# A change to a kernel

A Trainium2 kernel in raw Bass. Each change is traced through the code before it is run; then its result is given, and at the end why.

## The inputs

From the reference program:

~~~python
kernel_name = 'mk_gnn_ffn_d1_gnn_r8_2e3fff'
~~~

The reference program's inputs, by name, type and shape:

~~~text
x: float32 [3125, 1024]
src: int32 [50000]
dst: int32 [50000]
L0_gnn_W: float32 [1024, 1024]
L0_gnn_att_src: float32 [4, 256]
L0_gnn_att_dst: float32 [4, 256]
L0_gnn_bias: float32 [1024]
L0_ffn_weight: float32 [1024, 1024]
L0_ffn_bias: float32 [1024]
~~~

## The kernel

This version passes the check below. Parts that the changes do not touch are left out, as marked.

~~~python
import concourse.bass as bass
from concourse import mybir
from contextlib import ExitStack
F32 = mybir.dt.float32
BF16 = mybir.dt.bfloat16
I32 = mybir.dt.int32
ALU = mybir.AluOpType
ACT = mybir.ActivationFunctionType
AX = mybir.AxisListType
P = 128
N = 3125
D = 1024
# ... lines 13 to 16 left out
TILES = -(-N // P)
NP = TILES * P
LAST_ROWS = N - (TILES - 1) * P
# ... lines 20 to 40 left out
QB = D // QBLOCK
# ... lines 42 to 46 left out
class Chain:
    def __init__(self, eng, sem):
        self.eng, self.sem, self.base, self.n = eng, sem, 0, 0
    def mark(self, ins):
        ins.then_inc(self.sem, 1)
        self.n += 1
        return self.base + self.n
    def until(self, count):
        self.eng.wait_ge(self.sem, count)
    def link(self, ins):
        self.until(self.mark(ins))
# ... lines 58 to 70 left out
def block_scales(nc, chain, src, scale, inv):
    chain.link(nc.vector.tensor_reduce(out=scale, in_=blocks(src), axis=AX.X, op=ALU.max, apply_absolute_value=True))
    chain.link(nc.vector.tensor_scalar(scale, scale, 1.0 / QMAX, 1e-30, ALU.mult, ALU.max))
    return nc.vector.reciprocal(inv, scale)
# ... lines 75 to 77 left out
    chain.link(nc.vector.scalar_tensor_tensor(out=y, in0=step, scalar=6.0625, in1=y, op0=ALU.mult, op1=ALU.subtract))
# ... lines 79 to 82 left out
def power_scale(nc, chain, largest, low, scale, inverse, top):
    chain.link(nc.vector.tensor_scalar(low, largest, 2.0 ** -100, None, ALU.max))
    chain.link(nc.vector.tensor_scalar(low.bitcast(I32), low.bitcast(I32), EXPONENT, None, ALU.bitwise_and))
    chain.link(nc.vector.tensor_scalar(scale.bitcast(I32), low.bitcast(I32), -1.0, float((254 + top) << 23), ALU.mult, ALU.add))
    chain.link(nc.vector.tensor_scalar(inverse.bitcast(I32), low.bitcast(I32), float(-(top << 23)), None, ALU.add))
def inverse_root(nc, chain, root, value, out, tmp):
    chain.link(nc.vector.reciprocal(out, root))
    chain.link(nc.vector.tensor_scalar(tmp, out, out, value, ALU.mult, ALU.mult))
    chain.link(nc.vector.tensor_scalar(tmp, tmp, -0.5, 1.5, ALU.mult, ALU.add))
    chain.link(nc.vector.tensor_tensor(out=out, in0=out, in1=tmp, op=ALU.mult))
STAT_LINKS = 2
ROOT_LINKS = 4
def program(nc, x, src, dst, W, att_src, att_dst, gnn_bias, ffn_w, ffn_bias, out, upto=4):
    d_xnT = nc.dram_tensor("d_xnT", (TILES, P, D), F32, kind="Internal").ap()
    d_xp = nc.dram_tensor("d_xp", (NP, 2 * D), F16, kind="Internal").ap()
# ... lines 98 to 112 left out
        def sem(name):
            return ctx.enter_context(nc.semaphore(name))
        return sb, ps, sem
    with whole:
        sb, ps, sem = maker(whole)
# ... lines 118 to 150 left out
        if upto >= 3:
            back = ExitStack()
            with back:
                sb, ps, sem = maker(back)
                acc = sb("acc", [P, TILES, D])
# ... lines 156 to 159 left out
def normalise(nc, maker, g):
# ... lines 161 to 165 left out
    with ctx:
        sb, ps, sem = maker(ctx)
# ... lines 168 to 231 left out
        def _(sp):
            for a, vec in enumerate((att_src, att_dst)):
                sp.dma_start(att_row[a * KC:(a + 1) * KC, :], vec.rearrange("h (u c) -> (h u) c", c=P)).then_inc(att_in, 16)
            def load(t, j, n=P):
                sp.wait_ge(xn_ready, t + 1)
                sp.dma_start(xt[j][0:n, :], x[bass.ds(t * P, n), :]).then_inc(x_in[j], 16)
            sp.wait_ge(pads_set, 2)
            cut = (P - 1) * EC
            for tile, vec in ((dst1, dst), (src1, src)):
                sp.dma_start(tile[0:P - 1, 0:EC], vec[0:cut].rearrange("(p c) -> p c", c=EC)).then_inc(edges_in, 16)
                sp.dma_start(tile[P - 1:P, 0:E - cut], vec[cut:E].unsqueeze(0)).then_inc(edges_in, 16)
            sp.dma_start(dfirst[:, :], dst[0:(ET - 1) * SUB * P + 1:SUB * P].unsqueeze(0),
                         allow_slow_non_contiguous=True).then_inc(edges_in, 16)
            for c in range(KC):
                sp.dma_start(w[:, c, :], W[c * P:(c + 1) * P, :]).then_inc(w_in[c], 16)
                if c % 2:
                    load(c // 2, c // 2)
            def store(t, j):
                sp.wait_ge(xnT_ready, t + 1)
                sp.dma_start(g["d_xnT"][bass.ds(t, 1), :, :].rearrange("o p n -> (o p) n"),
                             xnT[j][:, :, :].rearrange("p c n -> p (c n)")).then_inc(xnT_out[j], 16)
            with sp.Fori(0, TURNS - 1) as i:
                for j in range(XS):
                    load(XS * i + j + XS, j)
                    store(XS * i + j, j % 2)
            load(TILES - 1, 0, LAST_ROWS)
            sp.dma_start(g["wf"][:, :, :], g["ffn_w"].rearrange("(c p) n -> p c n", p=P)).then_inc(g["wf_in"], 16)
            for t in range(TILES - 1 - XS, TILES):
                store(t, t % 2)
            sp.wait_ge(xnT_out[0], 16 * (TILES // 2 + 1))
            sp.wait_ge(xnT_out[1], 16 * (TILES // 2))
# ... lines 263 to 277 left out
        def _(dve):
# ... lines 279 to 291 left out
            def stat(t, j, n):
# ... lines 293 to 297 left out
                nc.vector.tensor_scalar(mv[j % 2][:, 1:2], mv[j % 2][:, 1:2], EPS, None, ALU.add).then_inc(var_ready, 1)
# ... lines 299 to 327 left out
            def turn(i, j):
# ... lines 329 to 334 left out
                guess = own.mark(nc.vector.reciprocal(rstd[s][:, :], std[s][:, :]))
                both = own.mark(nc.vector.bn_stats(stats[:, 1, :], xt[to][:, 512:1024]))
                own.until(guess)
                square = own.mark(nc.vector.tensor_scalar(newton[:, :], rstd[s][:, :], rstd[s][:, :], mv[s][:, 1:2], ALU.mult, ALU.mult))
                own.until(square)
                factor = own.mark(nc.vector.tensor_scalar(newton[:, :], newton[:, :], -0.5, 1.5, ALU.mult, ALU.add))
                own.until(both)
                dve.sem_inc(dve_turn, 1)
                moments = own.mark(nc.vector.bn_aggr(mv_to[:, :], stats[:, :, :].rearrange("p a b -> p (a b)")))
                own.until(factor)
                better = own.mark(nc.vector.tensor_tensor(out=rstd[s][:, :], in0=rstd[s][:, :], in1=newton[:, :], op=ALU.mult))
                own.until(moments)
                nc.vector.tensor_scalar(mv_to[:, 1:2], mv_to[:, 1:2], EPS, None, ALU.add).then_inc(var_ready, 1)
                own.until(better)
# ... lines 349 to 360 left out
        def _(act):
# ... lines 362 to 364 left out
            def norm(t, j):
                act.wait_ge(rstd_ready, t + 1)
                act.wait_ge(tr_done, t + 1)
                nc.scalar.activation(xn[j % 2][:, :], xt[j][:, :], ACT.Identity, bias=shift[j % 2][:, :],
                                     scale=rstd[j % 2][:, :]).then_inc(xn_ready, 1)
            def tile(t, s, n):
# ... lines 371 to 374 left out
                nc.scalar.activation(xnT[s][:, :, :].rearrange("p c n -> p (c n)"), tr_ps[s][:, :],
                                     ACT.Copy).then_inc(xnT_ready, 1)
            def keep(t, s):
                act.wait_ge(lg_done, t + 1 + SLOTS)
                nc.scalar.activation(logitsT[:, bass.ds(t, 1), :].rearrange("v o n -> v (o n)"), lg_ps[s][0:2 * HEADS, 0:P],
                                     ACT.Copy).then_inc(lg_kept, 1)
            def keep_wa(c):
                act.wait_ge(wa_done, c + 1)
                nc.scalar.activation(waT[:, c * P:(c + 1) * P], lg_ps[c % 2][0:2 * HEADS, 0:P], ACT.Copy).then_inc(waT_kept, 1)
            for c in range(KC):
# ... lines 385 to 387 left out
                nc.scalar.activation(wT[c % 2][:, :], tr_ps[c % 2][:, :], ACT.Copy).then_inc(wT_kept, 1)
# ... lines 389 to 394 left out
            nc.scalar.activation(wa[:, :, :].rearrange("p c v -> p (c v)"), small_ps[:, 0:KC * 2 * HEADS], ACT.Copy).then_inc(wa_kept, 1)
# ... lines 396 to 414 left out
            nc.scalar.activation(logits[:, :, :].rearrange("p t v -> p (t v)"), small_ps[:, 0:TILES * 2 * HEADS],
                                 ACT.Copy).then_inc(logits_kept, 1)
# ... lines 417 to 496 left out
def project(nc, maker, g):
# ... lines 498 to 508 left out
    with ctx:
        sb, ps, sem = maker(ctx)
# ... lines 511 to 515 left out
        scale = sb("q_scale", [P, QB])
# ... lines 517 to 519 left out
        low = sb("low", [P, 2])
# ... lines 521 to 624 left out
        def _(sp):
            def load(t, j):
                sp.wait_ge(xp_done, t + 1)
                sp.dma_start(xnT[j][:, :, :].rearrange("p c n -> p (c n)"),
                             d_xnT[bass.ds(t, 1), :, :].rearrange("o p n -> (o p) n")).then_inc(xnT_in[j], 16)
            def store(t, j):
                sp.wait_ge(xp_low, t + 1 + 3)
                sp.dma_start(d_xp[bass.ds(t * P, P), :], xp[j][:, :, :].rearrange("p a n -> p (a n)")).then_inc(xp_out[j], 16)
                sp.dma_start(d_own[bass.ds(t * P, P), :], own_row[j][:, :]).then_inc(xp_out[j], 16)
            sp.dma_start(bias8[:, :], gnn_bias.rearrange("(p c) -> p c", c=KC)).then_inc(bias8_in, 16)
            sp.dma_start(bias_row, gnn_bias.unsqueeze(0)).then_inc(bias_row_in, 16)
            for t in range(3):
                load(t, t)
            with sp.Fori(0, KC - 1) as i:
                for j in range(3):
                    load(3 * i + j + 3, j)
                    store(3 * i + j, j)
            load(TILES - 1, 0)
            for t in range(TILES - 4, TILES):
                store(t, t % 3)
            sp.wait_ge(segmax_ready, 1)
            sp.dma_start(d_segmax.rearrange("(p c) h -> p (c h)", c=EC),
                         segmax[:, :, :].rearrange("p c h -> p (c h)")).then_inc(segmax_out, 16)
            for j in range(3):
                sp.wait_ge(xp_out[j], 32 * len(range(j, TILES, 3)))
        @block.gpsimd
        def _(pool):
# ... lines 652 to 693 left out
            nc.gpsimd.tensor_tensor(out=edge, in0=edge, in1=head[:, :, HEADS:2 * HEADS], op=ALU.add).then_inc(edge_ready, 1)
# ... lines 695 to 704 left out
        def _(dve):
# ... lines 706 to 721 left out
            power_scale(nc, own, g_ps[:, 2 * P:2 * P + 1], low[:, 0:1], xp_scale[:, :], xp_inverse[:, :], 4)
            power_scale(nc, own, g_ps[:, 2 * P + 1:2 * P + 2], low[:, 1:2], wd_scale[:, :], wd_inverse[:, :], 13)
# ... lines 724 to 728 left out
            own.link(nc.vector.tensor_tensor_scan(cinc[:, :], count[:, :], zero_t[:, :], 0.0, ALU.add, ALU.add))
# ... lines 730 to 733 left out
            nc.vector.tensor_tensor(out=tf[:, :], in0=tf[:, :], in1=irow[:, :], op=ALU.add).then_inc(tf_ready, 1)
# ... lines 735 to 737 left out
            own.link(nc.vector.scalar_tensor_tensor(out=startf[:, :], in0=has[:, :], scalar=-float(2 * EP), in1=startf[:, :],
                                                    op0=ALU.mult, op1=ALU.add))
            own.link(nc.vector.tensor_scalar(startf[:, :], startf[:, :], float(2 * EP), None, ALU.add))
            own.link(nc.vector.tensor_scalar(lastf[:, :], g_ps[:, 0:TILES], -1.0, 0.0, ALU.add, ALU.max))
            nc.vector.tensor_copy(start_i[:, :], startf[:, :])
            own.link(nc.vector.tensor_copy(last_i[:, :], lastf[:, :]))
            own.link(nc.vector.tensor_scalar(has[:, :], has[:, :], -1.0, BIG, ALU.add, ALU.mult))
            dve.wait_ge(stair_done, 1)
            for c in range(CH):
                own.link(nc.vector.tensor_scalar(tmp[:, 0:ET], g_ps[:, 512:512 + ET], kcol[:, c:c + 1], None, ALU.is_le))
                own.link(nc.vector.tensor_reduce(out=etile[:, c:c + 1], in_=tmp[:, 0:ET], axis=AX.X, op=ALU.add))
            nc.vector.sem_inc(plan_read, 1)
            own.link(nc.vector.tensor_scalar(etile[:, :], etile[:, :], -1.0, 0.0, ALU.add, ALU.max))
# ... lines 751 to 758 left out
            own.link(nc.vector.tensor_scalar(fence, same[:, :], -1.0, BIG, ALU.add, ALU.mult))
# ... lines 760 to 766 left out
            def turn(o):
                row = wf[:, bass.ds(o, 1), :].rearrange("p o n -> p (o n)")
                own.link(block_scales(nc, own, row, scale[:, :], inv[:, :]))
# ... lines 770 to 772 left out
                nc.vector.tensor_tensor(out=blocks(wq[:, :]), in0=blocks(wq[:, :]), in1=spread(scale[:, :]),
# ... lines 774 to 794 left out
            for v in range(2 * HEADS):
                last = nc.vector.tensor_tensor_scan(head[:, :, v], same[:, :], head[:, :, v], 0.0, ALU.mult, ALU.add)
# ... lines 797 to 802 left out
            def forward(start):
                for h in range(HEADS):
                    last = nc.vector.tensor_tensor_scan(segmax[:, :, h], fence, edge[:, :, h], start(h), ALU.add, ALU.max)
                own.link(last)
            def backward(start):
                for h in range(HEADS):
                    run = segmax[:, :, h][:, ::-1]
                    last = nc.vector.tensor_tensor_scan(run, last_fence[:, ::-1], run, start(h), ALU.add, ALU.max)
# ... lines 811 to 827 left out
            own.link(nc.vector.tensor_scalar(whole[:, :], whole[:, :], -1.0, BIG, ALU.add, ALU.mult))
            own.link(nc.vector.tensor_scalar(joins[:, :], joins[:, :], -1.0, BIG, ALU.add, ALU.mult))
# ... lines 830 to 832 left out
            nc.vector.tensor_tensor_scan(carry[:, :], carry[:, :], erow[:, 0, :], -BIG, ALU.add, ALU.max)
            own.link(nc.vector.tensor_tensor_scan(back_carry[:, ::-1], back_carry[:, ::-1], erow[:, 3, :][:, ::-1], -BIG,
                                                  ALU.add, ALU.max))
            nc.vector.memset(cin[:, 0, 0:1], -BIG)
            nc.vector.memset(cin[:, 1, P - 1:P], -BIG)
            nc.vector.tensor_tensor(out=cin[:, 0, 1:P], in0=carry[:, 0:P - 1], in1=joins[:, 1:P], op=ALU.add)
            nc.vector.tensor_tensor(out=cin[:, 1, 0:P - 1], in0=back_carry[:, 1:P], in1=joins[:, 1:P], op=ALU.add).then_inc(cin_ready, 1)
# ... lines 840 to 845 left out
            own.link(nc.vector.tensor_tensor(out=most_edge, in0=most_edge, in1=head[:, :, HEADS:2 * HEADS], op=ALU.add))
# ... lines 847 to 854 left out
            own.link(nc.vector.scalar_tensor_tensor(out=far, in0=dstT, scalar=-float(P - 1), in1=dstT, op0=ALU.add, op1=ALU.mult))
            own.link(nc.vector.tensor_scalar(far, far, 0.0, float(FAR), ALU.is_gt, ALU.mult))
            nc.vector.tensor_tensor(out=by_sub(srcT), in0=kept_steps(xp_ps[0][:, 0:SUB * KCOLS]), in1=by_sub(far), op=ALU.add)
# ... lines 858 to 865 left out
            own.link(nc.vector.tensor_tensor(out=nself_v, in0=node_src, in1=node_dst, op=ALU.add))
            own.link(nc.vector.scalar_tensor_tensor(out=nself_v, in0=nself_v, scalar=SLOPE, in1=nself_v, op0=ALU.mult, op1=ALU.max))
            dve.wait_ge(nmax_in, 16 * TILES)
            own.link(nc.vector.tensor_tensor(out=nmax_v, in0=nmax_v, in1=has[:, :].unsqueeze(2).to_broadcast([P, TILES, HEADS]),
                                             op=ALU.add))
            own.link(nc.vector.tensor_tensor(out=nmax_v, in0=nmax_v, in1=node_src, op=ALU.max))
            own.link(nc.vector.tensor_tensor(out=nmax_v, in0=nmax_v, in1=node_dst, op=ALU.add))
# ... lines 873 to 875 left out
        def _(act):
            act.sem_inc(xp_kept, 3)
            def keep(t, j, n):
# ... lines 879 to 881 left out
                nc.scalar.activation(own_row[j][:, :], xp_ps[j][:, :], ACT.Copy)
                nc.scalar.activation(xp[j][:, 0, :], xp_ps[j][:, :], ACT.Copy, scale=xp_scale[:, :]).then_inc(xp_kept, 1)
            def keep_w(o):
                act.wait_ge(wtr_done, o + 1 + 1)
                nc.scalar.activation(wdT[:, :, 0, bass.ds(o * P, P)], g_ps[:, :].rearrange("p (c n) -> p c n", n=P),
                                     ACT.Copy, scale=wd_scale[:, :]).then_inc(wd_high, 1)
# ... lines 888 to 902 left out
            for h in range(HEADS):
                half = slice((h % 2) * SUB * KCOLS, (h % 2 + 1) * SUB * KCOLS)
                last = nc.scalar.activation(by_sub(numT[:, h, :]), kept_steps(xp_ps[1 + h // 2][:, half]), ACT.Copy, scale=NUM_SCALE)
            last.then_inc(num_high, 1)
            act.wait_ge(num_low, 1)
            nc.scalar.activation(numT[:, :, :], numT16[:, :, 0:HEADS, 0].rearrange("p k h -> p h k"), ACT.Copy)
# ... lines 909 to 971 left out
def aggregate(nc, maker, g):
    tables, srcT, dstT, numT, numT16, tile_row, acc, zsum, d_xp = (
        g[k] for k in ("tables", "srcT", "dstT", "numT", "numT16", "tile_row", "acc", "zsum", "d_xp"))
# ... lines 975 to 980 left out
    with ctx:
        sb, ps, sem = maker(ctx)
# ... lines 983 to 997 left out
        mm_done = sem("mm_done")
# ... lines 999 to 1006 left out
        def _(pool):
# ... lines 1008 to 1019 left out
            for k in range(TURN, STEPS):
                pool.wait_ge(mm_done, SUB * (k + 1))
                gather(k % TURN, lambda u: srcT[:, u * KT + k:u * KT + k + 1])
                if k < EARLY:
                    nc.gpsimd.memset(acc[:, k, :], 0.0).then_inc(cleared, 1)
        @block.vector
        def _(dve):
            def one_hots(k, j):
                dve.wait_ge(mm_done, SUB * (k + 1))
# ... lines 1029 to 1031 left out
            def weights(k, j, s):
                for u in range(SUB):
                    dve.wait_ge(hot_ready, SUB * k + u + 1)
                    dve.wait_ge(mm_done, SUB * (k + 1) + u + 1)
# ... lines 1036 to 1048 left out
            nc.vector.memset(acc[:, EARLY:TILES, :], 0.0)
            nc.vector.memset(acc[:, 0:TURN, :], 0.0).then_inc(ends_cleared, 1)
            dve.wait_ge(ends_cleared, 1)
            def turn(k, j, early=False, last=False):
# ... lines 1053 to 1059 left out
                dve.wait_ge(mm_done, SUB * (k + 1 + TURN))
                dve.wait_ge(added, k + SB)
                dve.wait_ge(z_added, k + 2)
                s_acc = acc[:, bass.ds(t, 1), :].rearrange("p o n -> p (o n)")
                z_acc = zsum[:, bass.ds(t, 1), :].rearrange("p o n -> p (o n)")
                nc.vector.tensor_tensor(out=z_acc, in0=z_ps[j % 2][:, 0:V], in1=z_acc, op=ALU.add).then_inc(z_added, 1)
                nc.vector.tensor_tensor(out=s_acc, in0=sum_ps[j % SB][:, :], in1=s_acc, op=ALU.add).then_inc(added, 1)
# ... lines 1067 to 1075 left out
        def _(act):
            def weights(k, j):
                for u in range(SUB):
                    act.wait_ge(hot_ready, SUB * k + u + 1)
                    act.wait_ge(mm_done, SUB * (k + 1) + u + 1)
                    for h in range(HEADS):
                        last = nc.scalar.activation(wgt[j % WB][u][:, h, :], hot[j % TURN][u][:, :], ACT.Copy,
                                                    scale=col(numT[:, h, :], u, k))
# ... lines 1084 to 1090 left out
        def _(pe):
            pe.sem_inc(mm_done, SUB * TURN)
            pe.sem_inc(added, SB)
            pe.sem_inc(z_added, 2)
            def step(k, j, n):
                s, z, x, w = j % SB, j % 2, xg[j % TURN], wgt[j % WB]
                pe.wait_ge(arrived[j % TURN], n)
                pe.wait_ge(added, k + 1)
                for u in range(SUB):
                    pe.wait_ge(high_ready, SUB * k + u + 1)
                    pe.wait_ge(low_ready, SUB * k + u + 1)
                    for h in range(HEADS):
                        for n, (a, b) in enumerate(((0, 0), (0, 1), (1, 0))):
                            last = nc.tensor.matmul(
                                sum_ps[s][:, h * C:(h + 1) * C], w[u][:, a * HEADS + h, :],
                                x[u][:, b, h * C:(h + 1) * C],
                                start=(u == 0 and h % 2 == 0 and n == 0), stop=(u == SUB - 1 and h % 2 == 1 and n == 2),
                                skip_group_check=True)
                    if u == 0:
                        last.then_inc(mm_done, 1)
                pe.wait_ge(z_added, k + 1)
                for u in range(SUB):
                    last = nc.tensor.matmul(z_ps[z][:, 0:V], hot[j % TURN][u][:, :],
                                            numT16[:, bass.ds(u * KT + k, 1), :, 0].rearrange("p o v -> p (o v)"),
                                            start=(u == 0), stop=(u == SUB - 1))
                last.then_inc(mm_done, 1)
            per = ROUND // TURN
            with pe.Fori(0, ROUNDS) as i:
                for j in range(ROUND):
                    step(ROUND * i + j, j, 16 * SUB * (per * i + j // TURN + 1))
            for j in range(TURN):
                step(ROUNDS * ROUND + j, j, 16 * SUB * (ROUNDS * per + 1))
def finish(nc, maker, g):
    x, ffn_bias, out, d_own = (g[k] for k in ("x", "ffn_bias", "out", "d_own"))
    ident, self_num, wdT, acc, zsum, tables = (g[k] for k in ("ident", "self_num", "wdT", "acc", "zsum", "tables"))
    xp_inverse, wd_scale, wd_inverse = g["xp_inverse"], g["wd_scale"], g["wd_inverse"]
    LAST = TILES - 1
    XN = 3
    ctx = ExitStack()
    with ctx:
        sb, ps, sem = maker(ctx)
        xn = [tables[:, j * D:(j + 1) * D] for j in range(XN)]
        xqT = [tables[:, j * D:(j + 1) * D].bitcast(F16).rearrange("p (v c n) -> p v c n", v=2, c=KC) for j in range(XN, XN + 2)]
        step = sb("fstep", [P, D])[:, :]
        z32 = sb("z32", [P, TILES, HEADS])
        inv_z = sb("inv_z", [P, TILES, HEADS])
        acc_w = sb("acc_w", [P, TILES, HEADS])
        self_w = sb("self_w", [P, TILES, HEADS])
        out_scale = sb("out_scale", [P, 1])
        xr = [sb(f"xr{j}", [P, D]) for j in range(2)]
        own_row = [sb(f"own_row{j}", [P, D]) for j in range(2)]
        lin = [sb(f"lin{j}", [P, D]) for j in range(2)]
        bias_f = sb("bias_f", [1, D])
        bias_part = [sb(f"bias_part{j}", [1, D], BF16) for j in range(3)]
        bias3 = sb("bias3", [3, D], BF16)
        ones3 = sb("ones3", [3, P], BF16)
        stats = sb("fstats", [P, 2, 6])
        mv = [sb(f"fmv{j}", [P, 2]) for j in range(2)]
        std = [sb(f"fstd{j}", [P, 1]) for j in range(2)]
        rstd = [sb(f"frstd{j}", [P, 1]) for j in range(2)]
        shift = [sb(f"fshift{j}", [P, 1]) for j in range(2)]
        newton = sb("fnewton", [P, 1])
        scale = [sb(f"fscale{j}", [P, QB]) for j in range(XN)]
        inv = [sb(f"finv{j}", [P, QB]) for j in range(2)]
        tr_ps = [ps(f"ftr_ps{j}", [P, D]) for j in range(2)]
        mm_ps = [ps(f"fmm_ps{j}", [P, D]) for j in range(2)]
        bias_in = sem("bias_in")
        parts_ready = sem("parts_ready")
        bias3_in = sem("bias3_in")
        x_in = [sem(f"fx_in{j}") for j in range(2)]
        own_in = [sem(f"own_in{j}") for j in range(2)]
        ratios_ready = sem("ratios_ready")
        own_scaled = sem("own_scaled")
        x1_ready = sem("x1_ready")
        var_ready = sem("fvar_ready")
        std_ready = sem("fstd_ready")
        rstd_ready = sem("frstd_ready")
        xn_ready = sem("fxn_ready")
        scales_ready = sem("scales_ready")
        y_ready = sem("y_ready")
        grid_ready = sem("grid_ready")
        xq_ready = sem("xq_ready")
        tr_done = sem("ftr_done")
# ... lines 1174 to 1180 stand in the diff
        rows = lambda t: P if t < LAST else LAST_ROWS
        @block.sync
        def _(sp):
            def load(t):
                if t >= 2:
                    sp.wait_ge(x1_ready, t - 1)
# ... lines 1187 to 1208 stand in the diff
                pool.wait_ge(scales_ready, t + 1)
                nc.gpsimd.tensor_tensor(out=blocks(xn[t % XN]), in0=blocks(xn[t % XN]), in1=spread(inv[t % 2][:, :]),
                                        op=ALU.mult).then_inc(y_ready, 1)
            def rescale(t):
# ... lines 1213 to 1223 stand in the diff
            own.link(nc.vector.tensor_tensor(out=z32[:, :, :], in0=zsum[:, :, 0:HEADS], in1=zsum[:, :, HEADS:2 * HEADS], op=ALU.add))
            own.link(nc.vector.scalar_tensor_tensor(out=z32[:, :, :], in0=z32[:, :, :], scalar=1.0 / NUM_SCALE,
                                                    in1=self_num[:, :, :], op0=ALU.mult, op1=ALU.add))
            own.link(nc.vector.reciprocal(inv_z[:, :, :], z32[:, :, :]))
            nc.vector.tensor_scalar(acc_w[:, :, :], inv_z[:, :, :], xp_inverse[:, :], 1.0 / NUM_SCALE, ALU.mult, ALU.mult)
            nc.vector.tensor_scalar(out_scale[:, :], wd_inverse[:, :], 1.0 / ROW_SCALE, None, ALU.mult)
            nc.vector.memset(ones3[:, :], 1.0)
            own.link(nc.vector.tensor_tensor(out=self_w[:, :, :], in0=self_num[:, :, :], in1=inv_z[:, :, :], op=ALU.mult))
            dve.sem_inc(ratios_ready, 1)
            def mix(t, heads=range(HEADS)):
                dve.wait_ge(own_scaled, t + 1)
                for h in heads:
                    cols = slice(h * C, (h + 1) * C)
                    last = nc.vector.scalar_tensor_tensor(
                        out=acc[:, t, cols], in0=acc[:, t, cols], scalar=acc_w[:, t, h:h + 1],
                        in1=own_row[t % 2][:, cols], op0=ALU.mult, op1=ALU.add)
                return last
            def x1(t):
                dve.wait_ge(x_in[t % 2], 16 * (t // 2 + 1))
                nc.vector.scalar_tensor_tensor(out=acc[:, t, :], in0=acc[:, t, :], scalar=0.0, in1=xr[t % 2][:, :], op0=ALU.max,
                                               op1=ALU.add).then_inc(x1_ready, 1)
            def moments(t):
                dve.wait_ge(x1_ready, t + 1)
                nc.vector.bn_stats(stats[:, 0, :], acc[:, t, 0:512])
                own.link(nc.vector.bn_stats(stats[:, 1, :], acc[:, t, 512:1024]))
                own.link(nc.vector.bn_aggr(mv[t % 2][:, :], stats[:, :, :].rearrange("p a b -> p (a b)")))
                nc.vector.tensor_scalar(mv[t % 2][:, 1:2], mv[t % 2][:, 1:2], EPS, None, ALU.add).then_inc(var_ready, 1)
            def root(t):
                s = t % 2
                dve.wait_ge(std_ready, t + 1)
                inverse_root(nc, own, std[s][:, :], mv[s][:, 1:2], rstd[s][:, :], newton[:, :])
                nc.vector.scalar_tensor_tensor(out=shift[s][:, :], in0=mv[s][:, 0:1], scalar=-1.0, in1=rstd[s][:, :],
                                               op0=ALU.mult, op1=ALU.mult).then_inc(rstd_ready, 1)
            def largest(t):
                dve.wait_ge(xn_ready, t + 1)
                if t >= XN:
                    dve.wait_ge(xq_ready, t - XN + 1)
                return own.mark(nc.vector.tensor_reduce(out=scale[t % XN][:, :], in_=blocks(xn[t % XN]), axis=AX.X, op=ALU.max,
                                                        apply_absolute_value=True))
            def bounded(t):
                return own.mark(nc.vector.tensor_scalar(scale[t % XN][:, :], scale[t % XN][:, :], 1.0 / QMAX, 1e-30, ALU.mult, ALU.max))
            def inverse(t):
                nc.vector.reciprocal(inv[t % 2][:, :], scale[t % XN][:, :]).then_inc(scales_ready, 1)
            def scales_and_mix(t, m):
                most = largest(t)
# ... lines 1269 to 1281 stand in the diff
                    guess = own.mark(nc.vector.reciprocal(rstd[s][:, :], std[s][:, :]))
                own.until(power)
                least = own.mark(nc.vector.tensor_scalar(step, step, 1.0, None, ALU.max))
                if r is not None:
                    own.until(guess)
                    square = own.mark(nc.vector.tensor_scalar(newton[:, :], rstd[s][:, :], rstd[s][:, :], mv[s][:, 1:2], ALU.mult, ALU.mult))
                own.until(least)
                near = own.mark(nc.vector.scalar_tensor_tensor(out=y, in0=step, scalar=6.0625, in1=y, op0=ALU.mult, op1=ALU.subtract))
                if r is not None:
                    own.until(square)
                    factor = own.mark(nc.vector.tensor_scalar(newton[:, :], newton[:, :], -0.5, 1.5, ALU.mult, ALU.add))
                own.until(near)
                cut = own.mark(nc.vector.tensor_scalar(y.bitcast(I32), y.bitcast(I32), -(1 << 18), None, ALU.bitwise_and))
                if r is not None:
                    own.until(factor)
                    better = own.mark(nc.vector.tensor_tensor(out=rstd[s][:, :], in0=rstd[s][:, :], in1=newton[:, :], op=ALU.mult))
                own.until(cut)
                nc.vector.scalar_tensor_tensor(out=y, in0=step, scalar=6.0, in1=y, op0=ALU.mult, op1=ALU.subtract).then_inc(grid_ready, 1)
                if r is not None:
                    own.until(better)
                    nc.vector.scalar_tensor_tensor(out=shift[s][:, :], in0=mv[s][:, 0:1], scalar=-1.0, in1=rstd[s][:, :],
                                                   op0=ALU.mult, op1=ALU.mult).then_inc(rstd_ready, 1)
            def low(t):
                j = t % 2
                dve.wait_ge(high_ready, t + 1)
# ... lines 1307 to 1319 stand in the diff
                for a in range(3):
                    own.link(nc.vector.tensor_copy(bias_part[a][:, :], bias_f[:, :]))
                    if a < 2:
                        own.link(nc.vector.tensor_tensor(out=bias_f[:, :], in0=bias_f[:, :], in1=bias_part[a][:, :], op=ALU.subtract))
                dve.sem_inc(parts_ready, 1)
            for t in range(2):
                own.link(mix(t))
                x1(t)
                moments(t)
                if t == 0:
                    root(0)
            root(1)
            own.until(largest(0))
# ... lines 1333 to 1339 stand in the diff
                elif t + 1 < TILES:
# ... lines 1341 to 1356 stand in the diff
            def scale_own(t):
                act.wait_ge(own_in[t % 2], 16 * (t // 2 + 1))
                for h in range(HEADS):
                    cols = slice(h * C, (h + 1) * C)
                    last = nc.scalar.activation(own_row[t % 2][:, cols], own_row[t % 2][:, cols], ACT.Copy, scale=self_w[:, t, h:h + 1])
                last.then_inc(own_scaled, 1)
            def deviation(t):
                act.wait_ge(var_ready, t + 1)
                nc.scalar.activation(std[t % 2][:, :], mv[t % 2][:, 1:2], ACT.Sqrt).then_inc(std_ready, 1)
            def norm(t):
                if t >= XN:
                    act.wait_ge(tr_done, t - XN + 1)
                act.wait_ge(rstd_ready, t + 1)
                nc.scalar.activation(xn[t % XN], acc[:, t, :], ACT.Identity, bias=shift[t % 2][:, :],
                                     scale=rstd[t % 2][:, :]).then_inc(xn_ready, 1)
            def high(t):
                j = t % 2
                act.wait_ge(tr_done, t + 1)
                if t >= 2:
# ... lines 1376 to 1381 stand in the diff
                deviation(t)
                norm(t)
            scale_own(2)
# ... lines 1385 to 1397 stand in the diff
                j = t % 2
                pe.wait_ge(xq_ready, t + 1)
                if t >= 2:
                    pe.wait_ge(low_ready, t - 1)
                for c in range(KC):
                    last = nc.tensor.transpose(tr_ps[j][:, c * P:(c + 1) * P], xn[t % XN][:, c * P:(c + 1) * P], ident[:, :])
                last.then_inc(tr_done, 1)
            def products(t):
# ... lines 1406 to 1412 stand in the diff
                for c in range(KC):
                    for a, b in ((0, 0), (0, 1), (1, 0)):
                        for half in range(2):
                            cols = slice(half * 512, (half + 1) * 512)
                            last = nc.tensor.matmul(mm_ps[j][:, cols], xqT[j][:, a, c, :], wdT[:, c, b, cols],
# ... lines 1418 to 1425 stand in the diff
    import numpy as _np
    import concourse.bacc as _bacc
    from concourse import mybir as _mybir
    from concourse.bass_utils import run_bass_kernel_spmd as _run
    nc = _bacc.Bacc("TRN2", target_bir_lowering=False, num_devices=1)
    arrays, args = {}, []
    for name in _INS:
        a = _np.ascontiguousarray(inputs[name])
        arrays[f"in_{name}_dram"] = a
        args.append(nc.dram_tensor(f"in_{name}_dram", a.shape, _mybir.dt.from_np(a.dtype), kind="ExternalInput").ap())
    args.append(nc.dram_tensor("out_0_dram", (N, D), F32, kind="ExternalOutput").ap())
    program(nc, *args)
    r = _run(nc, [arrays], core_ids=[0])
    return r.results[0]["out_0_dram"]
~~~

## The check

Each version is built for the chip and then run in the instruction-level simulator with its race detector on. The run must end, and the outputs must be finite and agree with the reference within bounds. A version can fail by a data race, a semaphore race, a deadlock, NaN or inf, wrong values, a read of memory that it has not written, or a refusal by the build. The simulator fills memory that was never written with NaN and refuses most reads of bytes that still belong to an earlier tile.

## Change 1, to the kernel above

~~~diff
--- before.py
+++ after.py
@@ -1174,7 +1174,8 @@
         high_ready = sem("fhigh_ready")
         low_ready = sem("flow_ready")
         mm_done = sem("fmm_done")
-        summed = sem("summed")
+        lin_ready = sem("lin_ready")
+        x1_out = [sem(f"x1_out{j}") for j in range(2)]
         stored = [sem(f"stored{j}") for j in range(2)]
         dve_own = sem("dve_own4")
         block = ctx.enter_context(nc.Block())
@@ -1187,22 +1188,22 @@
                 sp.dma_start(own_row[t % 2][:, :], d_own[t * P:(t + 1) * P, :]).then_inc(own_in[t % 2], 16)
                 sp.dma_start(xr[t % 2][0:rows(t), :], x[t * P:t * P + rows(t), :]).then_inc(x_in[t % 2], 16)
             def store(t):
-                sp.wait_ge(summed, t + 1)
-                sp.dma_start(out[t * P:t * P + rows(t), :], lin[t % 2][0:rows(t), :]).then_inc(stored[t % 2], 16)
+                sp.wait_ge(x1_ready, t + 1)
+                if t >= 2:
+                    sp.wait_ge(x1_out[t % 2], 16 * (t // 2))
+                sp.dma_start(out[t * P:t * P + rows(t), :], acc[0:rows(t), t, :]).then_inc(x1_out[t % 2], 16)
             sp.dma_start(bias_f[:, :], ffn_bias.unsqueeze(0)).then_inc(bias_in, 16)
             for t in range(3):
                 load(t)
+            store(0)
             sp.wait_ge(parts_ready, 1)
             for a in range(3):
                 sp.dma_start(bias3[a:a + 1, :], bias_part[a][:, :]).then_inc(bias3_in, 16)
             for t in range(3, TILES):
                 load(t)
-                if t >= 5:
-                    store(t - 5)
-            for t in range(TILES - 5, TILES):
-                store(t)
-            sp.wait_ge(stored[0], 16 * (TILES // 2 + 1))
-            sp.wait_ge(stored[1], 16 * (TILES // 2))
+                store(t - 2)
+            store(TILES - 2)
+            store(TILES - 1)
         @block.gpsimd
         def _(pool):
             def unscale(t):
@@ -1213,11 +1214,22 @@
                 pool.wait_ge(grid_ready, t + 1)
                 nc.gpsimd.tensor_tensor(out=blocks(xn[t % XN]), in0=blocks(xn[t % XN]), in1=spread(scale[t % XN][:, :]),
                                         op=ALU.mult).then_inc(xq_ready, 1)
+            def add(t):
+                pool.wait_ge(x1_out[t % 2], 16 * (t // 2 + 1))
+                pool.wait_ge(lin_ready, t + 1)
+                nc.gpsimd.dma_start(out[t * P:t * P + rows(t), :], lin[t % 2][0:rows(t), :],
+                                    accum_op=ALU.add).then_inc(stored[t % 2], 16)
             unscale(0)
             for t in range(TILES):
                 if t + 1 < TILES:
                     unscale(t + 1)
                 rescale(t)
+                if t >= 3:
+                    add(t - 3)
+            for t in range(TILES - 3, TILES):
+                add(t)
+            pool.wait_ge(stored[0], 16 * (TILES // 2 + 1))
+            pool.wait_ge(stored[1], 16 * (TILES // 2))
         @block.vector
         def _(dve):
             own = Chain(dve, dve_own)
@@ -1269,13 +1281,15 @@
                 mix(m, (0,))
                 own.until(most)
                 least = bounded(t)
-                mix(m, (1,))
+                mixed = own.mark(mix(m, (1, 2, 3)))
                 own.until(least)
                 inverse(t)
-                own.link(mix(m, (2, 3)))
+                own.until(mixed)
             def grid(t, r):
                 y, s = xn[t % XN], None if r is None else r % 2
                 dve.wait_ge(y_ready, t + 1)
+                if t >= 1:
+                    dve.wait_ge(grid_ready, t)
                 power = own.mark(nc.vector.tensor_scalar(step.bitcast(I32), y.bitcast(I32), EXPONENT, None, ALU.bitwise_and))
                 if r is not None:
                     dve.wait_ge(std_ready, r + 1)
@@ -1307,13 +1321,6 @@
                 nc.vector.scalar_tensor_tensor(
                     out=xqT[j][:, 1, :, :].rearrange("p c n -> p (c n)"), in0=tr_ps[j][:, :], scalar=ROW_SCALE,
                     in1=xqT[j][:, 0, :, :].rearrange("p c n -> p (c n)"), op0=ALU.mult, op1=ALU.subtract).then_inc(low_ready, 1)
-            def total(t):
-                j = t % 2
-                dve.wait_ge(mm_done, t + 1)
-                if t >= 2:
-                    dve.wait_ge(stored[j], 16 * (t // 2))
-                nc.vector.scalar_tensor_tensor(out=lin[j][:, :], in0=mm_ps[j][:, :], scalar=out_scale[:, :], in1=acc[:, t, :],
-                                               op0=ALU.mult, op1=ALU.add).then_inc(summed, 1)
             def bias_parts():
                 dve.wait_ge(bias_in, 16)
                 own.link(nc.vector.tensor_scalar(bias_f[:, :], bias_f[:, :], wd_scale[0:1, :], ROW_SCALE, ALU.mult, ALU.mult))
@@ -1333,7 +1340,9 @@
             own.until(bounded(0))
             inverse(0)
             bias_parts()
-            for t in range(TILES):
+            for t in range(TILES + 2):
+                if 0 <= t - 2 < TILES:
+                    low(t - 2)
                 if t + 2 < TILES:
                     scales_and_mix(t + 1, t + 2)
                     x1(t + 2)
@@ -1341,16 +1350,10 @@
                     own.until(largest(t + 1))
                     own.until(bounded(t + 1))
                     inverse(t + 1)
-                if t >= 1:
-                    low(t - 1)
                 if t + 2 < TILES:
                     moments(t + 2)
-                grid(t, t + 2 if t + 2 < TILES else None)
-                if t >= 2:
-                    total(t - 2)
-            low(LAST)
-            total(LAST - 1)
-            total(LAST)
+                if t < TILES:
+                    grid(t, t + 2 if t + 2 < TILES else None)
         @block.scalar
         def _(act):
             act.wait_ge(ratios_ready, 1)
@@ -1376,6 +1379,11 @@
                     act.wait_ge(mm_done, t - 1)
                 nc.scalar.activation(xqT[j][:, 0, :, :].rearrange("p c n -> p (c n)"), tr_ps[j][:, :], ACT.Copy,
                                      scale=ROW_SCALE).then_inc(high_ready, 1)
+            def linear(t):
+                act.wait_ge(mm_done, t + 1)
+                if t >= 2:
+                    act.wait_ge(stored[t % 2], 16 * (t // 2))
+                nc.scalar.activation(lin[t % 2][:, :], mm_ps[t % 2][:, :], ACT.Copy, scale=out_scale[:, :]).then_inc(lin_ready, 1)
             for t in range(2):
                 scale_own(t)
             for t in range(2):
@@ -1385,13 +1393,16 @@
             for t in range(TILES):
                 if t >= 1:
                     high(t - 1)
+                if t + 3 < TILES:
+                    scale_own(t + 3)
                 if t + 2 < TILES:
                     deviation(t + 2)
-                if t + 2 < TILES:
                     norm(t + 2)
-                if t + 3 < TILES:
-                    scale_own(t + 3)
+                if t >= 2:
+                    linear(t - 2)
             high(LAST)
+            linear(LAST - 1)
+            linear(LAST)
         @block.tensor
         def _(pe):
             def turned(t):
@@ -1406,7 +1417,7 @@
                 j = t % 2
                 pe.wait_ge(low_ready, t + 1)
                 if t >= 2:
-                    pe.wait_ge(summed, t - 1)
+                    pe.wait_ge(lin_ready, t - 1)
                 for half in range(2):
                     cols = slice(half * 512, (half + 1) * 512)
                     nc.tensor.matmul(mm_ps[j][:, cols], ones3[:, :], bias3[:, cols], start=True, stop=False)
@@ -1418,8 +1429,10 @@
                                                     start=False, stop=(c == KC - 1 and a == 1))
                 last.then_inc(mm_done, 1)
             pe.wait_ge(bias3_in, 48)
+            turned(0)
             for t in range(TILES):
-                turned(t)
+                if t + 1 < TILES:
+                    turned(t + 1)
                 products(t)
 _INS = ['x', 'src', 'dst', 'L0_gnn_W', 'L0_gnn_att_src', 'L0_gnn_att_dst', 'L0_gnn_bias', 'L0_ffn_weight', 'L0_ffn_bias']
 def kernel(**inputs):
~~~

### Trace

Step 1, the hunks in order.
- Semaphores: `summed` goes; `lin_ready` and `x1_out[0..1]` come.
- SP: `store(t)` now sends `acc[0:rows(t), t, :]` to `out` after `x1_ready`; `store(0)` comes early, then `load(t); store(t - 2)`, then stores 23 and 24. The final waits leave SP.
- Pool: `add(t)` accumulates `lin[t % 2]` into `out`; the `stored` final waits move here.
- DVE `scales_and_mix`: heads 1 to 3 form one marked group.
- DVE `grid`: new wait `grid_ready >= t`.
- DVE: `total` is removed; the loop runs to TILES + 2 with `low(t - 2)` first.
- ACT: `linear(t)` moves `mm_ps` to `lin`; `scale_own(t + 3)` is earlier.
- PE: `products` waits `lin_ready`; `turned` runs one tile ahead.

Step 2, constants. N = 3125 gives TILES = 25, LAST = 24, LAST_ROWS = 3125 - 3072 = 53. Even tiles number 13, odd 12. The Pool waits are 16 * 13 = 208 and 16 * 12 = 192, matching adds 0..21 in the loop plus 22..24 after it.

Step 3, SP coverage. `store(0)`, then t = 3 gives store(1), t = 24 gives store(22), then 23 and 24: each once. Can two stores share one `x1_out` semaphore in flight? store(2) waits x1_out[0] >= 16, store(24) waits 16 * 12 = 192, all twelve earlier even stores. Only one is ever open, so a full count means landed data.

Step 4, accumulate against store. Do both writes to rows of `out` race? `add(t)` waits `x1_out[t % 2] >= 16 * (t // 2 + 1)`: add(0) 16, add(3) 32, add(24) 208. The Trainium skill warns that an accumulating DMA must wait for the earlier DMA's semaphore; this does exactly that. Different tiles touch disjoint rows. Accumulation is required to come from GpSimd by the skill's DMA page, and it is; both sides are fp32 with equal shapes, 53 rows for the last. Both terms, x1 and the scaled product, appear once, so the sum equals the old `total`.

Step 5, `lin` reuse. `linear(t)` waits `stored[t % 2] >= 16 * (t // 2)`: t = 2 needs add(0), t = 24 needs 192, the adds 0..22. Add(t) waits `lin_ready >= t + 1`, incremented only by `linear`. Since add(t + 2) follows linear(t + 2), which followed add(t)'s completion, `stored[j]` has one DMA in flight.

Step 6, `mm_ps` and banks. `products(t)` waits `lin_ready >= t - 1`, so linear(t - 2) has read that buffer. Four 4 KiB PSUM tensors fill 16 KiB, two banks each. While ACT reads mm_ps[0], PE writes mm_ps[1] or a `tr_ps`, other banks. `linear` uses ACT Copy with a [P, 1] scale, a form present in `keep`. `out_scale` is written by DVE ahead of the linked `self_w` operation, and ACT begins with `act.wait_ge(ratios_ready, 1)`; DVE is strict FIFO and the linked instruction is waited for before `dve.sem_inc`. The value is available.

Step 7, `tr_ps` with PE running ahead. turned(t) waits `low_ready >= t - 1`, meaning low(t - 2) finished; that low itself waited for high(t - 2). turned(1) uses the other buffer. `xn[t % 3]` is rewritten by norm(t) after `tr_done >= t - 2`, turned(t - 3). No reader remains.

Step 8, `xqT`. high(t) waits `mm_done >= t - 1`, so products(t - 2) is over. low(t) writes half 1 after `high_ready >= t + 1`, inheriting that order. Removal of `total` removed a DVE wait on mm_done, but this chain replaces it.

Step 9, DVE same-engine hazards. Did the removed blocks protect `step`? grid(t) writes `step`, still read by grid(t - 1)'s `grid_ready` operation; `dve.wait_ge(grid_ready, t)` closes it. `newton` is closed by `own.until(better)`. `mv[s]`, read by grid(t - 2)'s shift operation, is rewritten in moments(t + 2); largest in iteration t - 1 waited xn_ready t + 1, hence norm(t), hence rstd_ready t + 1. `inv[(t + 1) % 2]` is overwritten after grid(t - 1) waited y_ready t. `scale` is guarded by `xq_ready >= t - 2` in `largest(t)`.

Step 10, `scales_and_mix`. Marks are most, least, mixed, in that order on one FIFO engine. `own.until(least)` precedes `inverse`, and `own.until(mixed)` precedes `x1(t + 2)`, which reads all heads. Head 0's operation is older than the marked one.

Step 11, deadlock, first trips. DVE needs xn_ready 1 for largest(0); ACT gives norm(0) in its prologue. SP is at `store(0)` needing x1(0), done. `bias_parts` raises parts_ready, so SP reaches load(3), whose x1_ready >= 2 holds. ACT iteration 0 blocks in scale_own(3) only until then, after which deviation(2) supplies std_ready 3 for grid(0). PE: turned(0), turned(1), then products(0) waits low(0). DVE iteration 1 needs norm(2) and deviation(3); ACT iteration 1 has high(0), needing tr_done 1. DVE iteration 2 starts with low(0), now possible. products(0) and turned(2) follow.

Step 12, middle trip t = 10. DVE low(8) needs high(8), ACT iteration 9, needing tr_done 9: turned(8) in PE iteration 7, which follows products(6), needing low(6) from DVE iteration 8. grid(10) needs deviation(12), ACT iteration 10 after high(9) and scale_own(13). high(9) needs turned(9), behind products(7): low(7), DVE iteration 9. load(13) needs x1_ready 12, x1(11), DVE iteration 9. linear(8) at the end of ACT iteration 10 needs low(8), already issued, and stored for add(6), Pool iteration 9. Pool iteration 9 needs grid(9) and inverse(10), both DVE iteration 9. Pool add(7) in iteration 10 needs linear(7), ACT iteration 9, issued after norm(11), which waits on grid(9). Every edge points backward, so there is no cycle.

Step 13, last trips. At t = 23 the `elif` handles scale 24; grid(23), grid(24) follow with r None. t = 25 runs low(23), t = 26 low(24). ACT's loop ends with linear(22) after low(22) in DVE iteration 24, then high(24), linear(23), linear(24). high(24) needs turned(24), behind products(22), which is met. PE's `if t + 1 < TILES` makes 25 turns. Pool drains adds 22, 23, 24.

Step 14, early `store` and `acc`. After x1(t), does anything write acc[:, t, :]? mix and x1 touch only their own tile, once, before x1_ready. Norm and moments read. The DMA read is therefore unopposed. SP's early `scale_own` partner, own_row[(t + 3) % 2], is overwritten only after x1(t + 1), which followed mix(t + 1).

Step 15, weighing. No fault was found. The riskiest new access is the read-modify-write of `out` by Pool, closed by `pool.wait_ge(x1_out[t % 2], 16 * (t // 2 + 1))`. What remains is the builder's or simulator's treatment of a DRAM accumulate, on which nothing printed objects. The forecast is a pass.

Verdict before the run: it passes the check (chance of passing: 87 in 100).

### Result

The version passed the check. It also gave the right result on a Trainium2 chip.

## Why change 1 passed

A near version failed with a data race:

~~~text
RaceCondition: Single-core race (core 0)
WRITE(fstep) without proper synchronization with prior op READ(fstep) which is DVE instruction #2519, but this WRITE is only synchronized with DVE instructions through #2518.
Prior Instruction I-9677 : DVE TensorScalarPtr wait:S[dve_own4]>=331 out=[dt.float32@tables_set+2048:[[6160, 128], [1, 1024]]] in=[dt.float32@fstep_set:[[1024, 128], [1, 1024]], 6, dt.float32@tables_set+2048:[[6160, 128], [1, 1024]]] op0=AluOpType.mult reverse0=False op1=AluOpType.subtract reverse1=False apply_transpose=False is_tensor_scalar_addr=False is_scalar_tensor_tensor=True is_tensor_tensor_scan=False negate_second_output=False  update:S[grid_ready]++1
[cut]
~~~

From that version to this one:

~~~diff
--- before.py
+++ after.py
@@ -1289,4 +1289,6 @@
                 y, s = xn[t % XN], None if r is None else r % 2
                 dve.wait_ge(y_ready, t + 1)
+                if t >= 1:
+                    dve.wait_ge(grid_ready, t)
                 power = own.mark(nc.vector.tensor_scalar(step.bitcast(I32), y.bitcast(I32), EXPONENT, None, ALU.bitwise_and))
                 if r is not None:
~~~

The easiest break is the scratch `step`. The `grid_ready` operation of `grid(t - 1)` reads it and the first of `grid(t)` overwrites it.

In the passing kernel `low(t - 1)` stood before `grid(t)`. Its wait `high_ready >= t` led back through `tr_done` and `xq_ready` to `grid_ready`. The change puts `low(t - 2)` there, which proves only `grid(t - 2)`.

While `scales_and_mix` or the `elif` scale work runs between two grids, later `own` waits cover the old reader. Before `grid(24)` neither runs.

The near version's message fits that spot. It names `wait:S[dve_own4]>=331`. Counting marks gives 26 before the loop, 13 for each of trips 0 to 22 (299, total 325), 2 for scale 24, and 4 in `grid(23)`: 331. `tables_set+2048` is `xn[2]`, and 23 % 3 = 2. So reader #2519 is the last operation of `grid(23)`, and the write to `fstep` is, likely, the first of `grid(24)`.

`dve.wait_ge(grid_ready, t)` asks for 24 there, which that reader's completion gives. The rule comes from the message and the code: here DVE's overwrite of `step` needs a wait or an explicit drain covering the reader. The accumulate into `out` is held by the `x1_out` wait.

The trace in hindsight. The forecast was right. Step 9 decided it: it asked whether the removed blocks protected `step` and closed it with `dve.wait_ge(grid_ready, t)`. It did not say that the moved `low` was the old protection, nor, like step 13, that the bare pair is `grid(23)` and `grid(24)`. The recounts hold: 208 and 192 for `stored`, twelve earlier even stores, and the trip 10 chain. Step 15's open doubt, how the DRAM accumulate is treated, is settled: the simulator accepted it, and the chip run gave the right result.

To carry over. When a software pipeline moves a stage one trip later, check which scratch reuse on the same engine its wait protected by way of other engines, and test the tail trips where intervening waits drop out.
